# A change to a kernel

A Trainium2 kernel in raw Bass. Each change is traced through the code before it is run; then its result is given, and at the end why.

## The inputs

From the reference program:

~~~python
kernel_name = 'mk_macaron_d2_jaxref_r8_c2bab6'
~~~

The reference program's inputs, by name, type and shape:

~~~text
L0_attn_x: float32 [4, 1024, 128]
L0_attn_qkv_w: float32 [384, 128]
L0_attn_qkv_b: float32 [384]
L0_attn_proj_w: float32 [128, 128]
L0_attn_proj_b: float32 [128]
L0_ffn_W_r: float32 [128, 128]
L0_ffn_W_k: float32 [128, 128]
L0_ffn_W_v: float32 [128, 128]
L0_ffn_mu_r: float32 [128]
L0_ffn_mu_k: float32 [128]
L1_attn_Wq: float32 [128, 128]
L1_attn_bq: float32 [128]
L1_attn_Wk: float32 [128, 128]
L1_attn_bk: float32 [128]
L1_attn_Wv: float32 [128, 128]
L1_attn_bv: float32 [128]
L1_attn_Wo: float32 [128, 128]
L1_attn_bo: float32 [128]
L1_ffn_norm_scale: float32 [128]
L1_ffn_w_router: float32 [8, 128]
L1_ffn_w_up: float32 [8, 512, 128]
L1_ffn_w_down: float32 [8, 128, 256]
~~~

## The kernel

This version passes the check below. Parts that the changes do not touch are left out, as marked.

~~~python
from contextlib import ExitStack
import numpy as np
import concourse.bass as bass
from concourse import mybir
F32 = mybir.dt.float32
BF16 = mybir.dt.bfloat16
I32 = mybir.dt.int32
U32 = mybir.dt.uint32
ALU = mybir.AluOpType
ACT_FN = mybir.ActivationFunctionType
AX_X = mybir.AxisListType.X
P = 128
BATCH, SEQ, DIM = 4, 1024, 128
TOKENS = BATCH * SEQ
TILES = TOKENS // P
TPB = SEQ // P
BANK = 512
TPG = BANK // P
GROUPS = TILES // TPG
HEADS, HD = 16, 8
VW = HD + 1
# ... lines 22 to 33 left out
UNITS = (SLOT_TILES + UNIT - 1) // UNIT
NG, NB, AHEAD, RING = 4, 2, 3, 8
# ... lines 36 to 41 left out
QK_ROWS = len(Q_PARTS) * HD
MAX_ROWS = 2
MAX_SCORE = 60.0
STACK = 64
PAIRS = HEADS // 2
HPG = 4
HEAD_GROUPS = HEADS // HPG
# ... lines 49 to 59 left out
L_LAG, L_START, NQ, NS, NST = HEAD_GROUPS, 1, 3, 8, 3
L_STEPS = [(g, c, gr) for g in range(GROUPS) for c in range(TPG) for gr in range(HEAD_GROUPS)]
L_OUT = (4, 5)
PAD = P // HPG
PRODUCT, SAME_BANK, OTHER = "uses the tensor engine", "goes on with its bank", "uses others only"
# ... lines 65 to 68 left out
        self.count, self.use, self.after, self.count_at = [0] * 8, {}, {}, {}
    def fill(self, key, bank):
        self.use[key] = (bank, self.count[bank])
# ... lines 72 to 74 left out
        self.after[stage] = list(self.count)
def attention_queries(b):
# ... lines 77 to 80 left out
        for which in range(2):
# ... lines 82 to 84 left out
    for i in range(4):
        if i < 3:
            yield from rotate(i + 1)
        yield OTHER, ("split", b, i)
# ... lines 89 to 95 left out
def attention_maxima(b):
    yield PRODUCT, ("ktop", b)
    for s in range(2):
        for first in range(0, PAIRS, HPG):
# ... lines 100 to 102 left out
def attention_divide(b, group, half):
    yield PRODUCT, ("div", b, group, half)
    if group == HEAD_GROUPS - 1:
        yield PRODUCT, ("turn", b, half)
        yield PRODUCT, ("proj", b, half)
        yield OTHER, ("rest",)
# ... lines 109 to 124 stand in the diff
    yield PRODUCT, ("ldiv", u)
    if c == TPG - 1:
        yield PRODUCT, ("lturn", g)
        yield PRODUCT, ("lproj", g)
        yield OTHER, ("rest",)
        yield OTHER, ("lstats", g)
def turn_of(works, count=2):
    out, products = [], 0
    for work in sorted(works, key=lambda one: one[0][0] != SAME_BANK)[:count]:
        if work[0][0] != OTHER:
# ... lines 135 to 142 left out
def second_mix(g):
    yield OTHER, ("mn", g)
# ... lines 145 to 182 left out
    for _, piece in list(attention_queries(0)) + list(attention_values(0)):
# ... lines 184 to 192 left out
    for piece in k.start:
        if piece[0] in MIX_BANKS:
# ... lines 195 to 227 left out
        for piece in out:
# ... lines 229 to 241 left out
    for piece in [p for out in k.a_plan for p in out]:
# ... lines 243 to 250 left out
    if piece[0] in ("norms", "val"):
        return piece[:3] if piece[3] == 0 else None
    if piece[0] in MIX_BANKS:
        return (piece[0], 1, piece[1])
    if piece[0] in ("xt", "ktop", "low", "wide", "max", "div", "turn", "proj"):
        return piece
    if piece[0] in ("lxt", "lz", "lv", "lkt", "lstate", "ldiv", "lturn", "lproj", "rext", "rscore", "rcount"):
        return piece
    return None
def plan_linear(k):
# ... lines 261 to 279 left out
        for piece in pieces:
# ... lines 281 to 284 left out
    for n in range(len(L_STEPS) + L_LAG):
        before, state, sums = [], None, None
        if n < len(L_STEPS):
            g, c, gr = L_STEPS[n]
# ... lines 289 to 298 left out
            if gr == HEAD_GROUPS - 1 and (u + 1) % TPB:
                state = ("lstate", u)
# ... lines 301 to 372 left out
        for piece in first:
# ... lines 374 to 378 left out
        for piece in second:
# ... lines 380 to 385 left out
def all_banks_free(E, k, stage):
    for bank in range(8):
        if k.banks.after[stage][bank]:
            E.wait_ge(k.free[bank], k.banks.after[stage][bank])
def dve_then(V, k, instruction):
    instruction.then_inc(k.dve_step, 1)
    k.dve_steps += 1
    V.wait_ge(k.dve_step, k.dve_steps)
# ... lines 394 to 399 left out
        instruction = V.bn_stats(out=k.stats[:, t, :], in_=k.x[:, t, :])
    dve_then(V, k, instruction)
    for t in range(g * TPG, (g + 1) * TPG):
        instruction = V.bn_aggr(out=k.moments[:, t, :], in_=k.stats[:, t, :])
# ... lines 404 to 412 left out
def dve_norm_factors(V, k, tiles=slice(0, TILES)):
# ... lines 414 to 419 left out
        instruction = V.tensor_scalar(out[:, i, :], k.x[:, t, :], k.moments[:, t, 0:1], k.rstd[:, t:t + 1],
                                      ALU.subtract, ALU.mult)
    instruction.then_inc(ready, 1)
def pe_turn_group(T, k, key, source):
    bank, n = k.use[key]
    if n:
        T.wait_ge(k.free[bank], n)
    for i in range(TPG):
        instruction = T.transpose(k.ps[:, bank, i * P:(i + 1) * P], source(i), k.ident[:, :])
    instruction.then_inc(k.full[bank], 1)
def sp_load(S, k, t):
# ... lines 431 to 437 left out
    for name in LATE_CONSTANTS:
        S.dma_start(k.const[name][:], t[name]).then_inc(k.late_in, 16)
def act_load(A, k, t):
    for name in MIX_CONSTANTS:
        A.dma_start(k.const[name][:], t[name]).then_inc(k.mix_in, 16)
    for name in ATTENTION_CONSTANTS:
        A.dma_start(k.const[name][:], t[name]).then_inc(k.attn_in, 16)
# ... lines 445 to 448 left out
def mix_loaded(E, k):
    E.wait_ge(k.mix_in, 16 * len(MIX_CONSTANTS))
    E.wait_ge(k.pool_filled, 1)
def attention_loaded(E, k):
    E.wait_ge(k.attn_in, 16 * len(ATTENTION_CONSTANTS))
def all_loaded(E, k):
    E.wait_ge(k.late_in, 16 * len(LATE_CONSTANTS))
def pe_mix(T, k, piece):
    d = k.mix
    kind, g = piece[0], piece[1] if len(piece) > 1 else None
    if kind not in MIX_BANKS:
        return
    b, at = g // 2, (g % 2) * BANK
    bank, n = k.use[kind, 0, g]
# ... lines 463 to 491 left out
    kind, g = piece[0], piece[1] if len(piece) > 1 else None
# ... lines 493 to 514 left out
        bank, n = k.use[kind, 0, g]
# ... lines 516 to 521 left out
        bank, n = k.use[kind, 0, g]
# ... lines 523 to 531 left out
def act_mix(A, k, piece):
    d = k.mix
    kind, g = piece[0], piece[1] if len(piece) > 1 else None
    if kind == "mt":
        b, at = g // 2, (g % 2) * BANK
        bank, n = k.use[kind, 0, g]
# ... lines 538 to 541 left out
        A.activation(d.xt[:, b % 2, 1 + at:1 + at + BANK], k.ps[:, bank, :], ACT_FN.Copy).then_inc(k.free[bank], 1)
    elif kind == "mk":
        bank, n = k.use[kind, 0, g]
# ... lines 545 to 548 left out
        A.activation(d.act[0][:, g % 2, :], d.relu[0][:, g % 2, :], ACT_FN.Square).then_inc(k.mix_act, 1)
    elif kind == "mr":
        bank, n = k.use[kind, 0, g]
# ... lines 552 to 555 left out
        A.activation(d.gate[0][:, g % 2, :], k.ps[:, bank, :], ACT_FN.Tanh, scale=0.5).then_inc(k.free[bank], 1)
# ... lines 557 to 560 left out
        bank, n = k.use["mv", 0, g]
# ... lines 562 to 567 left out
        kind, g = piece[0], piece[1] if len(piece) > 1 else None
        if kind not in MIX_BANKS:
            return
        key = (kind, 1, g)
        bank, n = k.use[key]
# ... lines 573 to 597 left out
        kind, g = piece[0], piece[1] if len(piece) > 1 else None
        if kind == "factors":
            dve_norm_factors(V, k, slice(piece[1], piece[2]))
        if kind not in ("mn", "mt", "mx", "mk", "mv", "ms"):
# ... lines 602 to 604 left out
        bank, n = k.use.get((kind, 1, g), (None, None))
# ... lines 606 to 639 left out
def act_second_mix(A, k):
    d = k.mix
    def side(piece):
        if piece[0] == "mr":
# ... lines 644 to 649 left out
            A.activation(d.gate[1][:, g % 2, :], k.ps[:, bank, :], ACT_FN.Tanh, scale=0.5).then_inc(k.free[bank], 1)
    return side
def pool_second_mix(G, k):
    d = k.mix
    def side(piece):
        kind, g = piece[0], piece[1] if len(piece) > 1 else None
        if kind == "md":
# ... lines 657 to 662 left out
            G.tensor_tensor(d.difference, xt[:, 1 + at:1 + at + BANK], xt[:, at:at + BANK],
                            ALU.subtract).then_inc(k.mix_diff, 1)
# ... lines 665 to 678 left out
def pe_attention_side(T, k):
    d, w = k.attn, k.const["qk_w"]
    def side(piece):
        kind, b = piece[0], piece[1] if len(piece) > 1 else None
# ... lines 683 to 737 left out
        elif kind == "low":
# ... lines 739 to 743 left out
            rows, sample = slice(s * STACK, s * STACK + QK_ROWS), BANK // (HPG * TPB)
# ... lines 745 to 778 left out
        elif kind == "proj":
            t_bank, t_n = k.use["turn", b, piece[2]]
            T.wait_ge(k.free[t_bank], t_n + 1)
# ... lines 782 to 792 left out
    for piece in k.start:
# ... lines 794 to 797 left out
def pe_attention(T, k):
# ... lines 799 to 801 left out
    def scores(n, b, group, half, kt):
        if group == half == kt == 0:
            T.wait_ge(k.a_max_in, 32 * (b + 1))
        for e in range(2):
# ... lines 806 to 809 left out
            for s in range(2):
                rows = slice(s * STACK, s * STACK + QK_ROWS + MAX_ROWS)
# ... lines 812 to 814 left out
    def weighted_sums(n, b, group, half, kt):
        T.wait_ge(k.a_exp, 2 * n + 2)
        if kt == 0:
            v_bank, v_n = k.use["val", b, HALVES - 1]
            T.wait_ge(k.free[v_bank], v_n + 1)
            if n:
                T.wait_ge(k.a_sums_out, n // TPB)
# ... lines 822 to 832 left out
        for piece in k.a_plan[n]:
# ... lines 834 to 840 left out
def pe_true_maxima(T, k, b):
    d = k.attn
    for i, (pair, qt, s, half) in enumerate(TRUE_TURNS):
        rows = slice(s * STACK, s * STACK + QK_ROWS)
# ... lines 845 to 861 left out
def dve_attention_side(V, k):
    d, bias = k.attn, k.const["attn_b"]
    def side(piece):
        kind, b = piece[0], piece[1] if len(piece) > 1 else None
        bank, n = k.use.get(bank_key(piece), (None, None))
# ... lines 867 to 885 left out
        elif kind == "split":
# ... lines 887 to 892 left out
            if b == 0:
                for part in range(2):
                    V.wait_ge(k.a_rounded, 2 * i + part + 1)
                    V.tensor_tensor(d.roped[:, s, :], d.roped[:, s, :], d.parts[:, s, place[part], :],
                                    ALU.subtract).then_inc(k.a_less, 1)
# ... lines 898 to 906 left out
        elif kind == "norms":
# ... lines 908 to 914 left out
            elif i < 2:
                V.wait_ge(k.full[bank], n + 1)
                V.tensor_copy(d.q_norm[:, half * TPG:(half + 1) * TPG, :].rearrange("p t h -> p (t h)"),
                              k.ps[:, bank, 0:TPG * HEADS]).then_inc(k.free[bank], 1)
                V.wait_ge(k.free[bank], n + 1)
        elif kind == "val" and piece[3]:
# ... lines 921 to 926 left out
            V.tensor_tensor(d.v[:, b % 2, half * TPG:(half + 1) * TPG, :, 0:HD],
                            k.ps[:, bank, :].rearrange("p (t h d) -> p t h d", t=TPG, h=HEADS),
                            v_bias[:, None, :, :].broadcast_to([P, TPG, HEADS, HD]), ALU.add).then_inc(k.free[bank], 1)
# ... lines 930 to 959 left out
        elif kind == "max":
# ... lines 961 to 966 left out
            V.tensor_tensor(d.max_parts[:, 1, :], k.ps[:, bank, 0:P], d.max_parts[:, 0, :],
                            ALU.subtract).then_inc(k.free[bank], 1)
# ... lines 969 to 993 left out
    for piece in k.start:
# ... lines 995 to 1000 left out
def dve_attention(V, k):
# ... lines 1002 to 1007 left out
    for n in range(len(A_STEPS) + A_LAG):
        for piece in k.a_plan[n]:
# ... lines 1010 to 1012 left out
        if k.a_sums[n]:
            b, group, half = k.a_sums[n]
            at = (b * HEAD_GROUPS + group) * HALVES + half
            V.wait_ge(k.a_pv, TPB * (at + 1))
            V.tensor_copy(d.sums[:, at % 2, :], k.ps[:, PV_BANK, :]).then_inc(k.a_sums_out, 1)
def act_start(A, k):
    d = k.attn
    for piece in k.start:
        act_mix(A, k, piece)
        if piece[0] == "split":
# ... lines 1023 to 1026 left out
            for part in range(3):
# ... lines 1028 to 1031 left out
                A.activation(d.parts[:, s, place[part], :], d.roped[:, s, :],
                             ACT_FN.Copy).then_inc(k.a_rounded if part < 2 else k.a_parts, 1)
# ... lines 1034 to 1048 left out
        for piece in k.a_plan[n]:
            mix(piece)
            route(piece)
def pool_blanks(G, k):
# ... lines 1053 to 1055 left out
    G.memset(d.v[:, :, :, :, HD:VW], 1.0).then_inc(k.a_filled, 1)
    G.wait_ge(k.a_filled, 1)
    for i in range(4):
        n, s = divmod(i, 2)
        rows = d.stack[n][s * STACK + 32:(s + 1) * STACK, 1, :, :].rearrange("p r t -> p (r t)").bitcast(F32)
        G.memset(rows, ones).then_inc(k.a_blank, 1)
        G.wait_ge(k.a_blank, i + 1)
def pool_attention_side(G, k):
    d = k.attn
    def side(piece):
        kind, b = piece[0], piece[1] if len(piece) > 1 else None
# ... lines 1067 to 1073 left out
        elif kind == "proj":
# ... lines 1075 to 1078 left out
            bias = k.const["attn_rows"][:, 1, :][:, None, :].broadcast_to([P, TPG, DIM])
            G.tensor_tensor(xg, xg, bias, ALU.add).then_inc(k.a_added, 1)
# ... lines 1081 to 1083 left out
    for piece in k.start:
# ... lines 1085 to 1092 left out
        for piece in pieces:
# ... lines 1094 to 1098 left out
def sp_attention(S, k, expert_w):
    d = k.attn
    def write_parts(b, i):
        qk, half = divmod(i, HALVES)
        done = k.a_parts_out[i % 2]
        for s in range(2):
            out = k.dram["parts"][b % 2, qk, s, :, :, half * BANK:(half + 1) * BANK].rearrange("k p t -> p k t")
            source = d.parts[s * STACK:(s + 1) * STACK, i % 2, :, :]
            if qk == 0:
                S.dma_start(out[:, 0:3, :], source).then_inc(done, 16)
            else:
                S.dma_start(out[:, 0:2, :], source[:, 0:2, :]).then_inc(done, 16)
                S.dma_start(out[:, 2:4, :], source[:, 0:3:2, :]).then_inc(done, 16)
    def stack_parts(b, qk):
        for row, slot in enumerate(ROW_SLOTS[qk]):
            for s in range(2):
                source = k.dram["parts"][b % 2, qk, s, slot:slot + 2].rearrange("k (d r) t -> (k d) (r t)", r=PAIRS)
                rows = slice(s * STACK + 16 * row, s * STACK + 16 * (row + 1))
# ... lines 1117 to 1132 left out
        bank, n = k.use["max", b]
# ... lines 1134 to 1146 left out
def attention_over(E, k):
    E.wait_ge(k.a_pv, len(A_STEPS))
# ... lines 1149 to 1151 left out
        kind, r = piece[0], piece[1] if len(piece) > 1 else 0
# ... lines 1153 to 1178 left out
def dve_route(V, k):
# ... lines 1180 to 1185 left out
    def side(piece):
        kind, r = piece[0], piece[1] if len(piece) > 1 else 0
        half, s = r % 2, r % 2
        tiles = slice(half * HALF, (half + 1) * HALF)
        bank, n = k.use.get(piece, (None, None))
        if kind in ("rfac", "rrms"):
# ... lines 1192 to 1222 left out
        elif kind == "rtop":
# ... lines 1224 to 1234 left out
            else:
                V.tensor_tensor(d.both[:, :, :], d.hot[0][:, :, :], d.hot[1][:, :, :], ALU.add).then_inc(k.e_both, 1)
                V.tensor_tensor(d.gap[:, :], d.top[:, 1, :], d.top[:, 0, :], ALU.subtract).then_inc(k.e_gap, 1)
# ... lines 1238 to 1302 left out
def act_route(A, k):
    d = k.moe
    def side(piece):
        kind, r = piece[0], piece[1] if len(piece) > 1 else 0
        half, s = r % 2, r % 2
        bank, n = k.use.get(piece, (None, None))
        if kind == "rext":
# ... lines 1310 to 1314 left out
            A.activation(d.xrt[:, g % 2, :], k.ps[:, bank, :], ACT_FN.Copy).then_inc(k.free[bank], 1)
        elif kind == "rweight":
            A.wait_ge(k.e_gap, r + 1)
            if r in BY_EXP:
                A.activation(d.gap[:, :], d.gap[:, :], ACT_FN.Exp).then_inc(k.e_gap_act, 1)
            else:
                A.activation(d.gap[:, :], d.gap[:, :], ACT_FN.Tanh, scale=0.5).then_inc(k.e_gap_act, 1)
        elif kind == "keep":
            g = piece[2]
            A.wait_ge(k.e_xr, HALF_GROUPS * (r + 1))
            for at in range(g * TPG, (g + 1) * TPG):
                t = half * HALF + at
                instruction = A.activation(k.x[:, t, :], k.x[:, t, :], ACT_FN.Identity, scale=d.keep[:, s, 0, at:at + 1],
                                           bias=d.keep[:, s, 1, at:at + 1])
# ... lines 1329 to 1333 left out
        kind, r = piece[0], piece[1] if len(piece) > 1 else 0
# ... lines 1335 to 1361 left out
        kind, r = piece[0], piece[1] if len(piece) > 1 else 0
# ... lines 1363 to 1370 left out
    V.tensor_copy(k.before[:, :], k.const["before"][:, :])
# ... lines 1372 to 1384 left out
        bank, n = k.use["egt", r, u]
# ... lines 1386 to 1401 left out
        bank, n = k.use["eht", r, u]
# ... lines 1403 to 1413 left out
        bank, n = k.use["edown", r, u]
# ... lines 1415 to 1430 left out
        for piece in first:
# ... lines 1432 to 1434 left out
        for piece in second:
# ... lines 1436 to 1442 left out
def dve_loop(V, k, r):
# ... lines 1444 to 1448 left out
    def turn(u):
        bank, n = k.use["egt", r, u]
# ... lines 1451 to 1455 left out
        V.tensor_scalar(d.gt[:, u % NB, 0:width, :].rearrange("p i c -> p (i c)"), k.ps[:, bank, 0:width * P],
                        k.const["norm_scale"][:, 0:1], None, ALU.mult).then_inc(k.free[bank], 1)
# ... lines 1458 to 1470 left out
        for piece in first:
# ... lines 1472 to 1474 left out
        for piece in second:
            side(piece)
def act_loop(A, k, r):
# ... lines 1478 to 1482 left out
    def silu(u):
        for i in range(unit_width(u)):
# ... lines 1485 to 1489 left out
            A.activation(d.silu[:, u % NB, i, :], k.ps[:, bank, HIDDEN:2 * HIDDEN], ACT_FN.Silu).then_inc(k.e_silu, 1)
    def turn_hidden(u):
        bank, n = k.use["eht", r, u]
# ... lines 1493 to 1497 left out
        A.activation(d.ht[:, u % NB, 0:width, :].rearrange("p i c -> p (i c)"), k.ps[:, bank, 0:width * HIDDEN],
                     ACT_FN.Copy).then_inc(k.free[bank], 1)
    def down(u):
        bank, n = k.use["edown", r, u]
# ... lines 1502 to 1505 left out
        A.activation(d.y[:, u % NG, 0:width, :].rearrange("p i c -> p (i c)"), k.ps[:, bank, 0:width * DIM],
                     ACT_FN.Copy).then_inc(k.free[bank], 1)
    for u in range(UNITS + 3):
        first, second = k.e_plan[r][u]
        for piece in first:
# ... lines 1511 to 1513 left out
        for piece in second:
# ... lines 1515 to 1525 left out
        for piece in first + second:
            side(piece)
def sp_loop(S, k, r, result):
# ... lines 1529 to 1531 left out
    def load(u):
        if loads_through(r, u) > 1:
            before = ("egt", r, u - NG) if u >= NG else ("egt", r - 1, u + UNITS - NG)
# ... lines 1535 to 1539 left out
        bank, n = k.use["edown", r, u]
# ... lines 1541 to 1549 left out
    for u in range(UNITS + 3):
# ... lines 1551 to 1553 left out
        for piece in first:
            side(piece)
        if 0 <= u - 3 < UNITS:
            store(u - 3)
        for piece in second:
# ... lines 1559 to 1572 stand in the diff
        T.wait_ge(k.free[bank], n)
    return bank
def pe_linear_side(T, k):
    d, w = k.lin, k.const["lin_w"]
    def take(key):
        return pe_take(T, k, key)
    def side(piece):
        kind, g = piece[0], piece[1] if len(piece) > 1 else None
        if kind == "lxt":
            T.wait_ge(k.l_xn, g + 1)
            pe_turn_group(T, k, piece, lambda i: d.xn[:, g % 2, i, :])
        elif kind == "lz":
# ... lines 1585 to 1589 left out
        elif kind == "lv":
            bank = take(piece)
            for i in range(TPG):
                instruction = T.matmul(k.ps[:, bank, i * P:(i + 1) * P], d.xt[:, g % 2, i * P:(i + 1) * P], w[:, 2, :],
                                       start=True, stop=True)
# ... lines 1595 to 1616 stand in the diff
                         stop=False).then_inc(k.l_inter, 1)
            T.wait_ge(k.l_sums_out, u + 1)
            for gr in range(HEAD_GROUPS):
                instruction = T.matmul(k.ps[:, bank, gr * HPG * VW:(gr + 1) * HPG * VW],
                                       d.sums[:, u % 2, gr * P:(gr + 1) * P], k.const["head_rows"][:, :],
                                       start=first, stop=first or gr == HEAD_GROUPS - 1)
            instruction.then_inc(k.full[bank], 1)
        elif kind == "lturn":
            h_bank, h_n = k.use["ldiv", g * TPG + TPG - 1]
            T.wait_ge(k.free[h_bank], h_n + 1)
            pe_turn_group(T, k, piece, lambda i: d.heads_out[:, g % 2, i, :])
        elif kind == "lproj":
            t_bank, t_n = k.use["lturn", g]
            T.wait_ge(k.free[t_bank], t_n + 1)
# ... lines 1631 to 1636 left out
def pe_linear(T, k):
    d = k.lin
    side = pe_linear_side(T, k)
    def take(key):
# ... lines 1641 to 1662 stand in the diff
        if gr == 0:
            if u >= 2:
                T.wait_ge(k.l_sums_out, u - 1)
            v_bank, v_n = k.use["lv", g]
            T.wait_ge(k.free[v_bank], v_n + 1)
        s_bank, s_n = k.use["lscore", n]
        T.wait_ge(k.free[s_bank], s_n + 1)
        for j in range(HPG):
            instruction = T.matmul(out[PAD * j:PAD * j + VW, :], d.v[:, g % NQ, c, gr * HPG + j, :],
# ... lines 1672 to 1676 left out
    for piece in k.l_first:
        side(piece)
    for n in range(len(L_STEPS) + L_LAG):
        before, state, after, extra = k.l_plan[n]
        for piece in before:
            side(piece)
        if n < len(L_STEPS) and n % HEAD_GROUPS == 0:
            scores(n, *L_STEPS[n][:2])
        if state:
            side(state)
        for piece in after:
            side(piece)
        for piece in extra:
            route(piece)
        if n >= L_LAG:
            weighted_sums(n - L_LAG, *L_STEPS[n - L_LAG])
    for piece in k.l_left:
        side(piece)
# ... lines 1695 to 1701 stand in the diff
        if kind == "lnorm":
            if g >= 2:
# ... lines 1704 to 1715 stand in the diff
                V.wait_ge(k.l_av, TPG * HEAD_GROUPS * (g - NQ + 1))
            v_bias = rows[:, 0, :].rearrange("p (h d) -> p h d", h=HEADS)
            V.tensor_tensor(d.v[:, g % NQ, :, :, 0:HD],
                            k.ps[:, bank, :].rearrange("p (t h d) -> p t h d", t=TPG, h=HEADS),
                            v_bias[:, None, :, :].broadcast_to([P, TPG, HEADS, HD]), ALU.add).then_inc(k.free[bank], 1)
        elif kind == "lln":
            i = piece[2]
            V.wait_ge(k.l_e[i], g + 1)
            if g and i == 0:
                V.wait_ge(k.l_q, g)
# ... lines 1726 to 1765 stand in the diff
            got = k.ps[:, bank, 0:HEADS * VW].rearrange("p (h c) -> p h c", c=VW)
            if u == 0:
                for s in range(NG):
                    V.wait_ge(k.e_store[s], 16 * UNITS // NG * HALVES)
            V.wait_ge(k.full[bank], n + 1)
            dve_then(V, k, V.reciprocal(d.inv[:, u % 2, :], got[:, :, HD]))
            V.tensor_tensor(d.heads_out[:, gg % 2, c, :].rearrange("p (h d) -> p h d", h=HEADS), got[:, :, 0:HD],
                            d.inv[:, u % 2, :, None].broadcast_to([P, HEADS, HD]), ALU.mult).then_inc(k.free[bank], 1)
# ... lines 1774 to 1782 left out
def dve_masks(V, k):
    d = k.lin
    V.tensor_scalar(d.hide[:, :], k.ident[:, :], -3.0e38, None, ALU.mult)
    causal = k.const["causal"][:, None, :].broadcast_to([P, HPG, P])
    V.tensor_scalar(d.later[:, :, :], causal, -1.0, 1.0, ALU.mult, ALU.add)
def dve_linear(V, k):
    d = k.lin
    side = dve_linear_side(V, k)
    for bank in L_OUT:
        V.wait_ge(k.free[bank], k.banks.after["loop1"][bank])
        instruction = V.memset(k.ps[:, bank, :], 0.0)
# ... lines 1794 to 1797 left out
    for piece in k.l_first:
        side(piece)
    for n in range(len(L_STEPS) + L_LAG):
        before, state, after, extra = k.l_plan[n]
        for piece in before:
            side(piece)
        if n < len(L_STEPS) and n % 2 == 0:
# ... lines 1805 to 1808 left out
            V.tensor_tensor(d.scores[:, n % NS, :].rearrange("p (j t) -> p j t", j=HPG),
                            k.ps[:, bank, :].rearrange("p (j t) -> p j t", j=HPG), causal,
                            ALU.mult).then_inc(k.free[bank], 1)
        if state:
            side(state)
        for piece in after:
            side(piece)
        for piece in extra:
            route(piece)
    for piece in k.l_left:
        side(piece)
        route(piece)
def act_linear_side(A, k):
    d = k.lin
    def side(piece):
        kind, g = piece[0], piece[1] if len(piece) > 1 else None
        bank, n = k.use.get(bank_key(piece), (None, None))
        if kind == "lxt":
            A.wait_ge(k.full[bank], n + 1)
            if g >= 2:
                v_bank, v_n = k.use["lv", g - 2]
                A.wait_ge(k.full[v_bank], v_n + 1)
# ... lines 1831 to 1841 stand in the diff
        elif kind == "lln":
            i = piece[2]
            A.wait_ge(k.l_e[i], g + 1)
# ... lines 1845 to 1855 stand in the diff
            if g >= NQ:
                A.wait_ge(k.l_av, TPG * HEAD_GROUPS * (g - NQ + 1))
            A.activation(d.k_tok[:, g % NQ, :, :].rearrange("p t c -> p (t c)"), k.ps[:, bank, :],
                         ACT_FN.Copy).then_inc(k.free[bank], 1)
        elif kind == "lturn":
            A.wait_ge(k.full[bank], n + 1)
            A.activation(d.proj_in[:, :], k.ps[:, bank, :], ACT_FN.Copy).then_inc(k.free[bank], 1)
    return side
def act_linear(A, k):
# ... lines 1865 to 1867 left out
    for piece in k.l_first:
        side(piece)
    for n in range(len(L_STEPS) + L_LAG):
        before, _, after, extra = k.l_plan[n]
        for piece in before:
            side(piece)
        if n < len(L_STEPS) and n % 2:
            bank, fill = k.use["lscore", n]
# ... lines 1876 to 1878 left out
            A.activation(d.scores[:, n % NS, :], k.ps[:, bank, :], ACT_FN.Relu).then_inc(k.free[bank], 1)
        for piece in after:
            side(piece)
        for piece in extra:
            route(piece)
        if k.l_sums[n] is not None:
            u = k.l_sums[n]
            A.wait_ge(k.l_av, HEAD_GROUPS * (u + 1))
            if u >= 2:
                d_bank, d_n = k.use["ldiv", u - 2]
                A.wait_ge(k.full[d_bank], d_n + 1)
            A.activation(d.sums[:, u % 2, :], k.ps[:, L_OUT[u % 2], :], ACT_FN.Copy).then_inc(k.l_sums_out, 1)
    for piece in k.l_left:
        side(piece)
        route(piece)
def pool_linear_side(G, k):
# ... lines 1895 to 1923 stand in the diff
    for piece in k.l_first:
        side(piece)
        route(piece)
    for n in range(len(L_STEPS) + L_LAG):
        before, state, after, extra = k.l_plan[n]
        for piece in before + ([state] if state else []) + after:
            side(piece)
        for piece in extra:
            route(piece)
    for piece in k.l_left:
# ... lines 1934 to 1938 left out
    def sbuf(self, name, shape, dtype=F32):
        return self.ctx.enter_context(self.nc.sbuf_tensor(f"{self.name}_{name}", shape, dtype))
# ... lines 1941 to 1943 left out
    d.rest = d.sbuf("rest", [P, 2])
# ... lines 1945 to 1978 left out
def experts_buffers(nc, ctx):
# ... lines 1980 to 1988 left out
    d.total, d.running, d.base = (d.sbuf(n, E8) for n in ("total", "running", "base"))
# ... lines 1990 to 2001 left out
    d.silu, d.h, d.ht = (room[:, i * NB:(i + 1) * NB, :].rearrange("p b (i c) -> p b i c", i=UNIT) for i in range(3))
    return d
def linear_buffers(nc, ctx, k):
# ... lines 2005 to 2016 stand in the diff
    return d
MIX_CONSTANTS = {"ident": [P, P], "mix_w": [P, 3, DIM], "mus": [P, 2]}
ATTENTION_CONSTANTS = {"qk_w": [P, 4, DIM], "attn_b": [P, 4], "qk_head": [P, HEADS], "same_head": [P, P],
                       "attn_vo": [P, 2, DIM], "attn_rows": [P, 2, DIM]}
LATE_CONSTANTS = {
    "causal": [P, P], "own_block": [P, HEADS * VW], "slot_tile": [P, SLOT_TILES], "rev_expert": [P, EXPERTS],
    "norm_scale": [P, 1],
    "lin_w": [P, 4, DIM], "lin_b": [P, 2], "lin_rows": [P, 2, DIM], "before": [P, P], "router": [P, EXPERTS],
    "head_rows": [P, HPG * VW], "head_in_four": [P, HPG],
}
def macaron_kernel(nc, t):
    k = Kernel()
    with ExitStack() as ctx:
        def sbuf(name, shape, dtype=F32):
            return ctx.enter_context(nc.sbuf_tensor(name, shape, dtype))
        def signal(name):
            return ctx.enter_context(nc.semaphore(name))
        def signals(name, count):
            return [signal(f"{name}{i}") for i in range(count)]
        k.x = sbuf("x", [P, TILES, DIM])
        k.ps = ctx.enter_context(nc.psum_tensor("ps", [P, 8, BANK], F32))
        k.const = {name: sbuf("c_" + name, shape)
                   for group in (MIX_CONSTANTS, ATTENTION_CONSTANTS, LATE_CONSTANTS) for name, shape in group.items()}
        k.ident = k.const["ident"]
        k.router = sbuf("router_scaled", [P, EXPERTS])
        k.before, k.ones_bf = sbuf("before_bf", [P, P], BF16), sbuf("ones_bf", [P, P], BF16)
# ... lines 2043 to 2051 left out
        with ExitStack() as early:
            k.cos, k.sin = (k.moe.xr[:, 0, i * TPB:(i + 1) * TPB, :].rearrange("p t c -> p (t c)") for i in range(2))
            k.attn = attention_buffers(nc, early, k)
            k.stack.append(early.enter_context(nc.sbuf_tensor("stack1", [P, 2, PAIRS, SEQ], BF16)))
# ... lines 2056 to 2066 left out
        k.free, k.full = signals("bank_free", 8), signals("bank_full", 8)
        k.dve_step, k.dve_steps = signal("dve_step"), 0
        k.x_in = signals("x_in", GROUPS)
# ... lines 2070 to 2078 left out
        k.a_stack_in, k.a_parts_out = signals("a_stack_in", 2), signals("a_parts_out", 2)
        k.true_scored, k.true_reduced = signals("true_scored", BATCH), signals("true_reduced", BATCH)
        k.expert_in = signal("expert_in")
        k.e_xr, k.e_both, k.e_gap, k.e_gap_act, k.e_slots, k.e_offsets, k.e_silu, k.e_kept, k.e_merged = (
            signal("e_" + n) for n in ("xr", "both", "gap", "gap_act", "slots", "offsets", "silu", "kept", "merged"))
        k.e_gather, k.e_store, k.e_back = signals("e_gather", NG), signals("e_store", NG), signals("e_back", RING)
        k.e_scattered, k.slots_zero, k.result_out = signals("e_scattered", HALVES), signal("slots_zero"), signal("result_out")
# ... lines 2086 to 2093 stand in the diff
        plan_attention(k)
        k.e_plan = {}
        plan_loop(k, 0)
        plan_loop(k, 1)
# ... lines 2098 to 2105 left out
        with nc.Block() as block:
# ... lines 2107 to 2138 left out
            def _(G):
# ... lines 2140 to 2144 left out
                for r in range(ROUNDS):
                    if r == 1:
                        G.memset(k.lin.v[:, :, :, :, HD:VW], 1.0).then_inc(k.l_v_one, 1)
# ... lines 2148 to 2166 left out
def constants():
# ... lines 2168 to 2175 left out
    own = (head[:, None] == ar(HEADS)[None, :]).astype(np.float32)
# ... lines 2177 to 2191 left out
def layout(i):
# ... lines 2193 to 2199 left out
    def rows(*bs):
# ... lines 2201 to 2227 left out
~~~

## The check

Each version is built for the chip and then run in the instruction-level simulator with its race detector on. The run must end, and the outputs must be finite and agree with the reference within bounds. A version can fail by a data race, a semaphore race, a deadlock, NaN or inf, wrong values, a read of memory that it has not written, or a refusal by the build. The simulator fills memory that was never written with NaN and refuses most reads of bytes that still belong to an earlier tile.

## Change 1, to the kernel above

~~~diff
--- before.py
+++ after.py
@@ -109,16 +109,16 @@
         yield OTHER, ("stats", b, half)
 def linear_prepare(g):
     yield PRODUCT, ("lxt", g)
-    for i in (1, 0):
+    for i in range(2):
         yield PRODUCT, ("lz", g, i)
         yield OTHER, ("lexp", g, i)
     yield PRODUCT, ("lv", g)
-    for i in (1, 0):
+    for i in range(2):
         yield OTHER, ("lln", g, i)
-    for i in (1, 0):
+    for i in range(2):
         yield OTHER, ("lsum", g, i)
-    for step in range(2):
-        yield OTHER, ("lmask", g, step)
+    for j in range(HPG - 1):
+        yield OTHER, ("lmask", g, j)
     yield PRODUCT, ("lkt", g)
 def linear_finish(u):
     g, c = divmod(u, TPG)
@@ -1559,14 +1559,8 @@
             side(piece)
 def inter_before(u):
     return u - (u + TPB - 1) // TPB
-def updates_before(u):
-    return sum(1 for x in range(u) if (x + 1) % TPB and x % TPB)
-def state_ready(E, k, u):
-    if u % TPB == 1:
-        bank, n = k.use["lstate", u - 1]
-        E.wait_ge(k.free[bank], n + 1)
-    else:
-        E.wait_ge(k.l_state, updates_before(u))
+def states_before(u):
+    return u - u // TPB
 def pe_take(T, k, key):
     bank, n = k.use[key]
     if n:
@@ -1595,22 +1589,24 @@
             instruction.then_inc(k.full[bank], 1)
         elif kind == "lkt":
             T.wait_ge(k.l_k, g + 1)
-            pe_turn_group(T, k, piece, lambda i: d.k[:, g % 2, i * P:(i + 1) * P])
+            pe_turn_group(T, k, piece, lambda i: d.k[:, g % NQ, i * P:(i + 1) * P])
         elif kind == "lstate":
             gg, c = divmod(g, TPG)
             bank = take(piece)
             for key in (("lkt", gg), ("lv", gg)):
                 t_bank, t_n = k.use[key]
                 T.wait_ge(k.free[t_bank], t_n + 1)
-            T.matmul(k.ps[:, bank, 0:HEADS * VW], d.k_tok[:, gg % NQ, c, :],
-                     d.v[:, gg % NQ, c, :, :].rearrange("p h c -> p (h c)"), start=True,
-                     stop=True).then_inc(k.full[bank], 1)
+            for gr in range(HEAD_GROUPS):
+                rows, heads = slice(32 * gr, 32 * (gr + 1)), slice(gr * HPG, (gr + 1) * HPG)
+                instruction = T.matmul(k.ps[rows, bank, 0:HPG * VW], d.k_tok[:, gg % NQ, c, rows],
+                                       d.v[:, gg % NQ, c, heads, :].rearrange("p h c -> p (h c)"), start=True, stop=True)
+            instruction.then_inc(k.full[bank], 1)
         elif kind == "ldiv":
             u, first = g, g % TPB == 0
             gg, c = divmod(u, TPG)
             bank = take(piece)
             if not first:
-                state_ready(T, k, u)
+                T.wait_ge(k.l_state, states_before(u))
                 T.wait_ge(k.l_q, gg + 1)
                 T.matmul(k.ps[:, bank, 0:HEADS * VW], d.q[:, gg % NQ, c * P:(c + 1) * P],
                          d.state[:, u % NST, :, :].rearrange("p h c -> p (h c)"), start=True,
@@ -1641,22 +1637,20 @@
         return pe_take(T, k, key)
     def scores(n, g, c):
         if c == 0:
-            T.wait_ge(k.l_q, g + 1)
-            T.wait_ge(k.l_masked[0], 2 * (g + 1))
-            T.wait_ge(k.l_masked[1], 2 * (g + 1))
+            T.wait_ge(k.l_k, g + 1)
+            T.wait_ge(k.l_masked[0], (HPG - 1) * (g + 1))
+            T.wait_ge(k.l_masked[1], g + 1)
         tokens = slice(c * P, (c + 1) * P)
         for gr in range(HEAD_GROUPS):
             bank = take(("lscore", n + gr))
             if gr % 2:
                 T.matmul(k.ps[:, bank, :], d.hide[:, :], d.later[:, :, :].rearrange("p j t -> p (j t)"), start=True,
                          stop=False)
-        for j in range(HPG):
-            for gr in range(HEAD_GROUPS):
-                rows, by_act = slice(32 * gr, 32 * (gr + 1)), gr % 2
-                instruction = T.matmul(k.ps[:, gr, j * P:(j + 1) * P], d.kz[rows, g % NQ, j, tokens],
-                                       d.q[rows, g % NQ, tokens], start=not by_act, stop=not by_act or j == HPG - 1)
-                if j == HPG - 1:
-                    instruction.then_inc(k.full[gr], 1)
+        for gr in range(HEAD_GROUPS):
+            rows = slice(32 * gr, 32 * (gr + 1))
+            T.matmul(k.ps[:, gr, :], d.k[rows, g % NQ, tokens],
+                     d.qz[rows, g % NQ, c, :, :].rearrange("p j t -> p (j t)"), start=not gr % 2,
+                     stop=True).then_inc(k.full[gr], 1)
     def weighted_sums(n, g, c, gr):
         u = g * TPG + c
         out = k.ps[:, L_OUT[u % 2], gr * P:(gr + 1) * P]
@@ -1695,7 +1689,7 @@
         route(piece)
 def dve_linear_side(V, k):
     d = k.lin
-    bias, rows = k.const["lin_b"], k.const["lin_rows"]
+    rows = k.const["lin_rows"]
     def side(piece):
         kind, g = piece[0], piece[1] if len(piece) > 1 else None
         bank, n = k.use.get(bank_key(piece), (None, None))
@@ -1704,12 +1698,6 @@
                 x_bank, x_n = k.use["lxt", g - 2]
                 V.wait_ge(k.full[x_bank], x_n + 1)
             dve_normalise(V, k, g, d.xn[:, g % 2, :, :], k.l_xn)
-        elif kind == "lz":
-            i = piece[2]
-            V.wait_ge(k.full[bank], n + 1)
-            if g:
-                V.wait_ge((k.l_q, k.l_k)[i], g)
-            V.tensor_scalar(d.z[:, i, :], k.ps[:, bank, :], bias[:, i:i + 1], None, ALU.add).then_inc(k.free[bank], 1)
         elif kind == "lv":
             V.wait_ge(k.full[bank], n + 1)
             if g >= NQ:
@@ -1726,40 +1714,32 @@
             if g and i:
                 V.wait_ge(k.l_k, g)
             dve_then(V, k, V.tensor_scalar(d.rest[:, i, :], d.e[:, i, :], 1.0, -1.0, ALU.add, ALU.add))
-            V.tensor_tensor(d.rest[:, i, :], d.e[:, i, :], d.rest[:, i, :], ALU.subtract).then_inc(k.l_rest[i], 1)
+            dve_then(V, k, V.tensor_tensor(d.rest[:, i, :], d.e[:, i, :], d.rest[:, i, :], ALU.subtract))
+            if i and g >= NQ:
+                V.wait_ge(k.full[HEAD_GROUPS - 1], k.use["lscore", TPG * HEAD_GROUPS * (g - NQ + 1) - 1][1] + 1)
+                t_bank, t_n = k.use["lkt", g - NQ]
+                V.wait_ge(k.full[t_bank], t_n + 1)
+            elif g >= NQ:
+                V.wait_ge(k.l_inter, inter_before(TPG * (g - NQ + 1)))
+                V.wait_ge(k.l_masked[0], (HPG - 1) * (g - NQ + 1))
+                V.wait_ge(k.l_masked[1], g - NQ + 1)
         elif kind == "lsum":
             i = piece[2]
-            if i:
-                V.wait_ge(k.l_ln[1], g + 1)
-                V.wait_ge(k.l_rest[1], g + 1)
-                dve_then(V, k, V.tensor_tensor(d.rest[:, 1, :], d.ln[:, 1, :], d.rest[:, 1, :], ALU.add))
-                if g >= 2:
-                    t_bank, t_n = k.use["lkt", g - 2]
-                    V.wait_ge(k.full[t_bank], t_n + 1)
-                    V.wait_ge(k.l_masked[0], 2 * (g - 1))
-                    V.wait_ge(k.l_masked[1], 2 * (g - 1))
-                V.scalar_tensor_tensor(d.k[:, g % 2, :], d.z[:, 1, :], 0.0, d.rest[:, 1, :], ALU.max,
-                                       ALU.add).then_inc(k.l_k, 1)
-            else:
-                V.wait_ge(k.l_ln[0], g + 1)
-                V.wait_ge(k.l_rest[0], g + 1)
-                dve_then(V, k, V.tensor_tensor(d.rest[:, 0, :], d.ln[:, 0, :], d.rest[:, 0, :], ALU.add))
-                if g >= NQ:
-                    last_bank, last_n = k.use["ldiv", TPG * (g - NQ) + TPG - 1]
-                    V.wait_ge(k.full[last_bank], last_n + 1)
-                V.scalar_tensor_tensor(d.q[:, g % NQ, :], d.z[:, 0, :], 0.0, d.rest[:, 0, :], ALU.max,
-                                       ALU.add).then_inc(k.l_q, 1)
+            V.wait_ge(k.l_ln[i], g + 1)
+            dve_then(V, k, V.tensor_tensor(d.rest[:, i, :], d.ln[:, i, :], d.rest[:, i, :], ALU.add))
+            out, done = ((d.q, k.l_q), (d.k, k.l_k))[i]
+            V.tensor_tensor(out[:, g % NQ, :], d.z[:, i, :], d.rest[:, i, :], ALU.add).then_inc(done, 1)
         elif kind == "lstate":
             u = g
-            own = d.state[:, (u + 1) % NST, :, :] if u % TPB == 0 else d.update[:, u % 2, :, :]
+            total, before = d.total[:, u % 2, :], d.total[:, (u + 1) % 2, :]
             V.wait_ge(k.full[bank], n + 1)
-            if u % TPB == 0 and u:
-                V.wait_ge(k.l_inter, inter_before(u - 1))
-            if updates_before(u - 1) and u:
-                V.wait_ge(k.l_state, updates_before(u - 1))
-            V.tensor_tensor(own, k.ps[:, bank, 0:HEADS * VW].rearrange("p (h c) -> p h c", c=VW),
-                            k.const["own_block"][:, :].rearrange("p (h c) -> p h c", c=VW),
-                            ALU.mult).then_inc(k.free[bank], 1)
+            if states_before(u) >= 2:
+                V.wait_ge(k.l_state, states_before(u) - 1)
+            if u % TPB == 0:
+                V.tensor_copy(total, k.ps[:, bank, 0:HPG * VW]).then_inc(k.free[bank], 1)
+            else:
+                V.wait_ge(k.free[k.use["lstate", u - 1][0]], k.use["lstate", u - 1][1] + 1)
+                V.tensor_tensor(total, k.ps[:, bank, 0:HPG * VW], before, ALU.add).then_inc(k.free[bank], 1)
         elif kind == "ldiv":
             u = g
             gg, c = divmod(u, TPG)
@@ -1831,11 +1811,15 @@
             A.activation(d.xt[:, g % 2, :], k.ps[:, bank, :], ACT_FN.Copy).then_inc(k.free[bank], 1)
         elif kind == "lz":
             i = piece[2]
-            A.wait_ge(k.free[bank], n + 1)
-            A.activation(d.e[:, i, :], d.z[:, i, :], ACT_FN.Abs).then_inc(k.l_abs[i], 1)
+            A.wait_ge(k.full[bank], n + 1)
+            if g:
+                A.wait_ge((k.l_q, k.l_k)[i], g)
+            bias = k.const["lin_b"][:, i:i + 1]
+            A.activation(d.e[:, i, :], k.ps[:, bank, :], ACT_FN.Abs, bias=bias).then_inc(k.l_abs[i], 1)
+            A.activation(d.z[:, i, :], k.ps[:, bank, :], ACT_FN.Relu, bias=bias).then_inc(k.free[bank], 1)
         elif kind == "lexp":
             i = piece[2]
-            if (g, i) == (0, 1):
+            if (g, i) == (0, 0):
                 A.preload_act_table_set("natural_log_exp_and_others")
             A.wait_ge(k.l_abs[i], g + 1)
             A.activation(d.e[:, i, :], d.e[:, i, :], ACT_FN.Exp, scale=-1.0).then_inc(k.l_e[i], 1)
@@ -1845,11 +1829,11 @@
             A.activation(d.ln[:, i, :], d.e[:, i, :], ACT_FN.Ln, bias=1.0).then_inc(k.l_ln[i], 1)
         elif kind == "lmask":
             j = piece[2]
-            A.wait_ge(k.l_k, g + 1)
+            A.wait_ge(k.l_q, g + 1)
             if g >= NQ:
                 last_bank, last_n = k.use["lscore", TPG * HEAD_GROUPS * (g - NQ + 1) - 1]
                 A.wait_ge(k.full[last_bank], last_n + 1)
-            A.activation(d.kz[:, g % NQ, j, :], d.k[:, g % 2, :], ACT_FN.Copy,
+            A.activation(d.qz[:, g % NQ, :, j, :], d.q[:, g % NQ, :].rearrange("p (t c) -> p t c", t=TPG), ACT_FN.Copy,
                          scale=k.const["head_in_four"][:, j:j + 1]).then_inc(k.l_masked[0], 1)
         elif kind == "lkt":
             A.wait_ge(k.full[bank], n + 1)
@@ -1895,29 +1879,30 @@
     d = k.lin
     def side(piece):
         kind, g = piece[0], piece[1] if len(piece) > 1 else None
-        if kind == "lmask":
-            j = 2 + piece[2]
-            G.wait_ge(k.l_k, g + 1)
+        if kind == "lmask" and piece[2] == 0:
+            j = HPG - 1
+            G.wait_ge(k.l_q, g + 1)
             if g >= NQ:
                 last_bank, last_n = k.use["lscore", TPG * HEAD_GROUPS * (g - NQ + 1) - 1]
                 G.wait_ge(k.full[last_bank], last_n + 1)
-            G.tensor_scalar(d.kz[:, g % NQ, j, :], d.k[:, g % 2, :], k.const["head_in_four"][:, j:j + 1], None,
-                            ALU.mult).then_inc(k.l_masked[1], 1)
+            G.tensor_scalar(d.qz[:, g % NQ, :, j, :], d.q[:, g % NQ, :].rearrange("p (t c) -> p t c", t=TPG),
+                            k.const["head_in_four"][:, j:j + 1], None, ALU.mult).then_inc(k.l_masked[1], 1)
         elif kind == "lproj":
             bank, n = k.use[piece]
             G.wait_ge(k.free[bank], n + 1)
             xg = k.x[:, g * TPG:(g + 1) * TPG, :]
             G.tensor_tensor(xg, xg, k.const["lin_rows"][:, 1, :][:, None, :].broadcast_to([P, TPG, DIM]),
                             ALU.add).then_inc(k.l_added, 1)
-        elif kind == "lstate" and g % TPB:
+        elif kind == "lstate":
             u = g
             bank, n = k.use[piece]
             G.wait_ge(k.free[bank], n + 1)
-            state_ready(G, k, u)
-            if inter_before(u - 1):
-                G.wait_ge(k.l_inter, inter_before(u - 1))
-            G.tensor_tensor(d.state[:, (u + 1) % NST, :, :], d.state[:, u % NST, :, :], d.update[:, u % 2, :, :],
-                            ALU.add).then_inc(k.l_state, 1)
+            if inter_before(max(u + 2 - NST, 0)):
+                G.wait_ge(k.l_inter, inter_before(u + 2 - NST))
+            total = d.total[:, u % 2, :].rearrange("p (j c) -> p j c", j=HPG)[:, None, :, :].broadcast_to([P, HEAD_GROUPS, HPG, VW])
+            G.tensor_tensor(d.state[:, (u + 1) % NST, :, :].rearrange("p (g j) c -> p g j c", j=HPG), total,
+                            k.const["own_block"][:, :].rearrange("p (g j c) -> p g j c", g=HEAD_GROUPS, j=HPG),
+                            ALU.mult).then_inc(k.l_state, 1)
     return side
 def pool_linear(G, k):
     side, route = pool_linear_side(G, k), pool_route(G, k)
@@ -2005,12 +1990,12 @@
     d = Stage(nc, ctx, "lin")
     spare = k.stack[0][:, :, :, :].rearrange("p a r t -> p (a r t)").bitcast(F32)[:, EXPERTS * EXPERT_COLS:]
     d.scores = d.sbuf("scores", [P, NS, BANK])
-    d.kz = d.sbuf("k_masked", [P, NQ, HPG, BANK])
-    d.q, d.k = spare[:, 0:NQ * BANK].rearrange("p (s n) -> p s n", s=NQ), d.sbuf("k", [P, 2, BANK])
+    d.qz = d.sbuf("q_masked", [P, NQ, TPG, HPG, P])
+    d.q, d.k = spare[:, 0:NQ * BANK].rearrange("p (s n) -> p s n", s=NQ), d.sbuf("k", [P, NQ, BANK])
     d.k_tok, d.v = d.sbuf("k_tok", [P, NQ, TPG, DIM]), d.sbuf("v", [P, NQ, TPG, HEADS, VW])
     d.xn, d.xt = by_tile(k.room[0][:, :, :]), k.room[1]
     d.z, d.e, d.ln, d.rest = k.room[2:6]
-    d.state, d.update = d.sbuf("state", [P, NST, HEADS, VW]), d.sbuf("update", [P, 2, HEADS, VW])
+    d.state, d.total = d.sbuf("state", [P, NST, HEADS, VW]), d.sbuf("total", [P, 2, HPG * VW])
     d.sums, d.inv = d.sbuf("sums", [P, 2, BANK]), d.sbuf("inv", [P, 2, HEADS])
     d.heads_out, d.proj_in = d.sbuf("heads_out", [P, 2, TPG, DIM]), spare[:, NQ * BANK:(NQ + 1) * BANK]
     d.hide, d.later = d.sbuf("hide", [P, P], BF16), d.sbuf("later", [P, HPG, P], BF16)
@@ -2086,8 +2071,7 @@
         k.l_xn, k.l_k, k.l_q, k.l_inter, k.l_state, k.l_av, k.l_sums_out, k.l_zero_out, k.l_v_one = (
             signal("l_" + n) for n in ("xn", "k", "q", "inter", "state", "av", "sums_out", "zero_out", "v_one"))
         k.l_added = signal("l_added")
-        k.l_abs, k.l_e, k.l_ln, k.l_rest, k.l_masked = (
-            signals("l_" + n, 2) for n in ("abs", "e", "ln", "rest", "masked"))
+        k.l_abs, k.l_e, k.l_ln, k.l_masked = (signals("l_" + n, 2) for n in ("abs", "e", "ln", "masked"))
         k.banks = Banks()
         k.use = k.banks.use
         plan_start(k)
~~~

### Trace

1. Hunks in order.
- `linear_prepare`: `lz/lexp/lln/lsum` now run i=0 first; `lmask` goes from 2 pieces to 3.
- `states_before` replaces `updates_before` and `state_ready`.
- PE `lkt` reads `d.k[g % NQ]`. PE `lstate` is four column-tile matmuls into [32 rows, 36 columns]. `ldiv` waits on `l_state`.
- `scores`: one matmul per gr, stationary `d.k`, moving `d.qz`, banks 0..3.
- DVE: `lz` removed, `lln` gains reuse waits, `lsum` shortened, `lstate` writes `d.total`.
- ACT: `lz` makes Abs and Relu from PSUM with a bias; `lmask` writes `d.qz`.
- Pool: one `lmask` (j=3); `lstate` writes every state.
- Buffers: `kz`→`qz`, `k` 2→3 slots, `update`→`total`. Semaphore `l_rest` removed.

2. Softplus chain. ACT waits `full[bank] >= n+1`, then `l_q` or `l_k >= g`, writes `e` and `z`, and frees the bank on the Relu. Abs is earlier on the same engine, whose queue the Trainium skill's TensorE and PSUM pages call strict FIFO. Exp waits `l_abs[i] >= g+1`. DVE `lln` waits `l_e`, makes `rest` with two `dve_then` steps, and `lsum` waits `l_ln`. So `l_rest` is replaced by DVE's own waits. Old z, ln and rest are last read by `lsum(g-1)`, and old e by the `lln(g-1)` pieces before it; ACT awaits the increment of `lsum(g-1)`. `max(z+b,0)+rest` equals `Relu(z+b)+rest`, so the values agree.

3. Who loads `lin_b` for ACT and `own_block` for Pool? Both are in `LATE_CONSTANTS`. ACT and Pool already read `head_in_four`, from the same list and under the same semaphore `late_in`. First use in the linear stage is thus after the same load wait.

4. Does z, now written by ACT, collide with an earlier user of `k.room`? ACT first waits `full[bank]` of `lz(0,0)`, a PE increment after PE's earlier work; the passing DVE write rested on that same wait. `preload_act_table_set` at (0,0) still precedes the first Exp in the new order.

5. Score shapes. `d.k[rows, slot, tokens]` is [32,128]; `d.qz[rows, slot, c]` is [32, 4×128]; the output is [128,512] fp32, one bank. Masking q by head instead of k by head gives the same product. Even gr: start=True. Odd gr: the `hide` product starts over the bank, then one accumulation. `scores` waits `l_k >= g+1`, `l_masked[0] >= 3(g+1)`, `l_masked[1] >= g+1`; ACT makes j=0,1,2 and Pool j=3. Masks follow `l_q`, so q is written too.

6. Reuse at g=3 (slot 0). q readers in group 0: two mask engines and the `ldiv` inter products u=1..3. `lln(3,0)` waits `inter_before(4)` = 4-11//8 = 3, `l_masked[0] >= 3`, `l_masked[1] >= 1`. k readers: scores and `lkt(0)`. `lln(3,1)` waits `full[3]` for lscore 15 and `full` of `lkt(0)`. gr=3 is the last score matmul issued, and the Trainium skill (TensorE) says matmuls complete in program order. qz writers keep the lscore wait. Last trip g=7: inter_before(20)=20-27//8=17, which is the number of u<20 with u%8≠0 (20-3). It closes.

7. State values. Row group gr holds k channels 32gr..32gr+31, four heads, times those heads' 36 v columns. `total` broadcast over g times `own_block` keeps block (g,j) = the partition's own head, as the old full product did. Output starts 0,32,64,96 are legal column tiles; `weighted_sums` uses the same starts. The zero region is per bank × quadrant, so four start=True matmuls do not disturb each other. All 128 rows × 36 columns are written before DVE reads them. DVE has one PSUM input; Pool reads only SBUF.

8. State counts. `lstate` exists for u=0..6, 8..14, and so on; states_before(8)=7, states_before(9)=8. `ldiv(1)` waits 1, `ldiv(7)` waits 7, `ldiv(9)` waits 8: exactly the producer each time. Pool at u writes slot (u+1)%3, last read by the inter product of u-2. It waits inter_before(u-1): u=8 gives 6 (u=1..6), u=9 gives 7. Closed. `before` at u=1 is slot 0, written at u=0, with DVE waiting on its own `free`. u=8 copies, so the absent u=7 is not read.

9. Reuse of `total`. DVE at u waits `l_state >= states_before(u)-1`. u=2: 1, so Pool u=0 is done. u=10: 8, so u=8 is done. u=8: states_before-1 = 6, so Pool u=0..5 are done. But slot 0 was last read by Pool at u=6, the seventh increment. This wait alone misses by one at u=8, 16, 24.

10. Does another edge order Pool `lstate(6)` before DVE `lstate(8)`? `ldiv(7)` waits 7, but it follows u=7's sums, which end at n=35, after `lstate(8)` in that step. The other edge is `scores` at n=32: `l_masked[1] >= 3`, Pool's `lmask(2)`. If Pool issues `lmask(2)` after `lstate(6)` (n=27, taking u as n//4), the chain is Pool → PE scores → `lstate(8)` → `full` → DVE, and the read is ordered.

11. The plan's placement lines are left out. `linear_prepare` has 14 pieces, and a group has 16 steps. If `turn_of` gives one piece per work per step and group 2's pieces start near n=17, the first `lmask`, the eleventh piece, falls near n=16+1+10=27 or later; Pool runs `before`, then the state, then `after`. On that spacing the mask follows `lstate(6)`. A denser plan would leave the read unordered. The printed lines do not settle it.

12. Deadlock. Pool `lstate(u)` waits for an inter product two units back, as in the passing code. DVE `lln` waits for work three groups back. DVE `lstate(u)` waits for Pool two states back. ACT `lz(g)` waits for DVE `lsum(g-1)`, which needs ACT work already issued. No cycle appears.

13. Space. qz equals kz at 24576 B; k adds 2048 B; total replaces update, saving 1152-288=864 B. Net +1184 B per partition. The total cannot be formed.

14. Forecast. Values, shapes, counts and three-slot reuse close. The riskiest new access is DVE's write of `d.total[:, 0]` at u=8 against Pool's read at u=6. It is closed only by `T.wait_ge(k.l_masked[1], g + 1)` if the mask comes after the state on Pool, which the piece count makes likely. A pass is expected, with a data race as the main alternative.

Verdict before the run: it passes the check (chance of passing: 60 in 100).

### Result

The version failed with a data race.

~~~text
RaceCondition: Single-core race (core 0)
WRITE(lin_total) without proper synchronization with prior op READ(lin_total) which is Pool instruction #210, but this WRITE is only synchronized with Pool instructions through #209.
Prior Instruction I-24243 :  PL TensorTensor wait:S[l_inter]>=4 out=[dt.float32@lin_state_set+144:[[432, 128], [1, 144]]] in=[dt.float32@lin_total_set:[[72, 128], [0, 4], [1, 36]], dt.float32@c_own_block_set:[[144, 128], [1, 144]]] op=AluOpType.mult  update:S[l_state]++1
Current Instruction I-19215 : DVE TensorCopy wait:S[l_state]>=6 out=[dt.float32@lin_total_set:[[72, 128], [1, 36]]] in=[dt.float32@ps_set+3584:[[4096, 128], [1, 36]]]  update:S[bank_free7]++1
~~~

## Trying a fix

Step 9 found it. The message's current line is the DVE copy of `lstate` u=8, with `S[l_state]>=6`. Pool #210 is `lstate(6)`, whose `l_inter>=4` is `inter_before(5)`, and it makes the seventh increment. Synchronization reaches only #209. DVE must wait for `states_before(u - 1)`.

~~~diff
--- before.py
+++ after.py
@@ -1734,6 +1734,6 @@
             total, before = d.total[:, u % 2, :], d.total[:, (u + 1) % 2, :]
             V.wait_ge(k.full[bank], n + 1)
-            if states_before(u) >= 2:
-                V.wait_ge(k.l_state, states_before(u) - 1)
+            if u >= 2:
+                V.wait_ge(k.l_state, states_before(u - 1))
             if u % TPB == 0:
                 V.tensor_copy(total, k.ps[:, bank, 0:HPG * VW]).then_inc(k.free[bank], 1)
~~~

`states_before(u - 1)` counts every Pool state up to u-2. It gives 7, 14 and 21 at u=8, 16 and 24, and equals the old count at every other u that waits. Pool `lstate(6)` needs only inter products 1 to 4 and an older DVE free, so no cycle is visible. No space or semaphore is added. The remaining risk is a second race that this one hid, or left-out plan order. Chance of passing: 86 in 100.

The patched version passed the check.

The run confirms that a count of 7 at u=8, and likewise 14 and 21, cures the fault; the patched version was not run on a chip. The wait adds no order beyond Pool's last read of the slot and gives up only DVE's early overwrite. The forecast's "needs only inter products 1 to 4 and an older DVE free" is too narrow: Pool also runs its earlier pieces in order. No other printed place needs mending.

## Why change 1 failed

The rule comes from the code: DVE may rewrite a slot of `d.total` only after Pool's last read of that slot is ordered before the write. The slot goes by the parity of u, while `l_state` counts only the states that exist, so the two part where u=7 is skipped.

On a chip the engines run independently, and the Trainium skill's architecture page calls unsynchronised access to the same memory a real hazard. Pool could read overwritten totals; timing may hide it (not run).

In the passing kernel u=8 wrote `d.state`, not `d.update`, and `updates_before(7)` = 6 covered Pool's u=1 to 6.

The trace in hindsight. Step 9 had the fault exactly: "This wait alone misses by one at u=8, 16, 24." Step 10 rightly said that the chain through `T.wait_ge(k.l_masked[1], g + 1)` helps only if Pool issues `lmask` of group 2 after `lstate(6)`. Step 11 rightly left the placement unsettled, but its "On that spacing the mask follows `lstate(6)`" rests on a guessed start and spacing, which the printed lines do not settle. Step 14 still called the order likely and forecast a pass on it.

The failing run shows that this chain did not order the read. The patched version passes with the direct wait, which needs no such chain.

The printed wait showed the intent. For u=2 and u=10 it names the increment of the slot's previous reader (the first and the eighth), but at u=8 it names the sixth of seven increments. A guard that is one short on its own count should have weighed more than a guessed schedule.

The counts in steps 6, 8 and 13 hold on recount.

To carry over. When a two-slot buffer is indexed by u but its release semaphore counts only some u, work out the required count at the first u after a skipped one. If the guard is short there, do not let an edge from an unprinted schedule close it.
